# A change to a kernel

A Trainium2 kernel in raw Bass for eight cores. Each change is traced through the code before it is run; then its result is given, and at the end why.

## The inputs

From the reference program:

~~~python
kernel_name = 'mk_seq_postln_d1_jaxref_4096_8fc910'
def setup_inputs(seed: int = 0):
    np.random.seed(seed)
    _w = jnp.asarray
    def _L0_attn_setup():
        import jax, jax.numpy as jnp
        import numpy as np
        import math
        D_MODEL = 2048
        D_STATE = 16
        EXPAND = 2
        D_INNER = D_MODEL * EXPAND
        DT_RANK = math.ceil(D_MODEL / 16)
        BATCH, SEQ_LEN = (2, 512)
        key = jax.random.key(seed)
        ks = jax.random.split(key, 6)
        x = jax.random.normal(ks[0], (BATCH, SEQ_LEN, D_INNER), dtype=jnp.float32)
        A_log = jnp.log(jax.random.uniform(ks[1], (D_INNER, D_STATE), minval=0.5, maxval=16.0, dtype=jnp.float32))
        D = jnp.ones((D_INNER,), dtype=jnp.float32)
        x_proj_w = 0.02 * jax.random.normal(ks[2], (DT_RANK + 2 * D_STATE, D_INNER), dtype=jnp.float32)
        dt_init_std = DT_RANK ** (-0.5)
        dt_proj_w = jax.random.uniform(ks[3], (D_INNER, DT_RANK), minval=-dt_init_std, maxval=dt_init_std, dtype=jnp.float32)
        dt = jnp.exp(jax.random.uniform(ks[4], (D_INNER,), dtype=jnp.float32) * (math.log(0.1) - math.log(0.001)) + math.log(0.001))
        dt = jnp.clip(dt, 0.0001, None)
        dt_proj_b = dt + jnp.log(-jnp.expm1(-dt))
        return {'x': x, 'A_log': A_log, 'D': D, 'x_proj_w': x_proj_w, 'dt_proj_w': dt_proj_w, 'dt_proj_b': dt_proj_b}
    _L0_attn_in = _L0_attn_setup()
    def _L0_ffn_setup():
        import jax, jax.numpy as jnp
        import numpy as np
        QMAX = 127.0
        key = jax.random.key(seed)
        k1, k2 = jax.random.split(key)
        input_act = jax.random.normal(k1, (4, 2048, 4096), dtype=jnp.float32)
        weight = jax.random.normal(k2, (4096, 4096), dtype=jnp.float32) * 0.02
        return {'input_act': input_act, 'weight': weight}
    _L0_ffn_in = _L0_ffn_setup()
    _d = {
        "L0_attn_x": _L0_attn_in["x"],
        "L0_attn_A_log": _L0_attn_in["A_log"],
        "L0_attn_D": _L0_attn_in["D"],
        "L0_attn_x_proj_w": _L0_attn_in["x_proj_w"],
        "L0_attn_dt_proj_w": _L0_attn_in["dt_proj_w"],
        "L0_attn_dt_proj_b": _L0_attn_in["dt_proj_b"],
        "L0_ffn_weight": _L0_ffn_in["weight"],
    }
    _x0 = _d["L0_attn_x"]
    _d["L0_attn_x"] = jax.random.normal(jax.random.fold_in(jax.random.key(seed), 1), (4, 2048, 4096), dtype=_x0.dtype)
    del _x0
    return _d
~~~

## The kernel

This version passes the check below. Parts that the changes do not touch are left out, as marked.

~~~python
from contextlib import ExitStack
import numpy as np
import concourse.bass as bass
import concourse.mybir as mybir
from concourse.bass_utils import run_bass_kernel_spmd
F32 = mybir.dt.float32
BF16 = mybir.dt.bfloat16
F16 = mybir.dt.float16
AF = mybir.ActivationFunctionType
OP = mybir.AluOpType
AX = mybir.AxisListType
MAGIC = 1536.0
EPS = 1e-5
def _build(D, P, L, N, R):
    assert D == 4096 and P == 1024 and L == 1024 and N == 16 and R == 128
    T = P + L
    NT = D // 128
    G = NT * N
    NC8 = L // 128
    XP = R + 2 * N
    NB = D // 128
    NJ = D // 512
    nc = bass.Bass("TRN2", target_bir_lowering=False)
    def dram_in(name, shape, dt=F32):
        return nc.dram_tensor(name, shape, dt, kind="ExternalInput").ap()
    xT = dram_in("xT", [D, T])
    x_own = dram_in("x_own", [L, D])
    alog_in = dram_in("alog", [128, NT * N])
    dvec_in = dram_in("dvec", [128, NT])
    dtb_in = dram_in("dtb", [128, NT])
    xpw_in = dram_in("xpw", [128, NT * XP])
    dtw_in = dram_in("dtw", [R, D])
    W_in = dram_in("W", [D, D])
    identb_in = dram_in("identb", [128, 128], BF16)
# ... lines 35 to 41 stand in the diff
    es = ExitStack()
    with es:
        def sem(name):
# ... lines 45 to 51 stand in the diff
        l_ye = sem("l_ye")
        l_dst = [sem(f"l_dst{k}") for k in range(2)]
        l_W = [sem(f"l_W{k}") for k in range(2)]
        l_dch = [sem(f"l_dch{k}") for k in range(4)]
        l_rst = [sem(f"l_rst{k}") for k in range(4)]
# ... lines 57 to 81 stand in the diff
            return stack.enter_context(nc.psum_tensor(name, [128, cols], dt))
        identb = sb(es, "identb_sb", 128, BF16)
        identh = sb(es, "identh_sb", 128, F16)
        identf = sb(es, "identf_sb", 128)
        eps_sb = sb(es, "eps_sb", 1)
# ... lines 87 to 102 left out
        dtin = sb(esAD, "dtin", T, BF16)
        dtw16 = sb(esAD, "dtw16", D, BF16)
        A_sb = sb(esAD, "A_sb", G)
        dtb = sb(esAD, "dtb_sb", NT)
        dvec = sb(esAD, "dvec_sb", NT)
        esX = ExitStack()
        alog = sb(esX, "alog_sb", G)
        xwf = sb(esX, "xwf", NT * XP)
        xw16 = sb(esX, "xw16", NT * XP, BF16)
        dwf = sb(esX, "dwf", D)
        xld = [sb(esX, f"xld{k}", T) for k in range(4)]
        xb = [sb(esX, f"xb{k}", T, BF16) for k in range(4)]
        ps_dtin = pst(esX, "ps_dtin", T)
        ps_bc = pst(esX, "ps_bc", T)
# ... lines 117 to 147 stand in the diff
        xqT = sb(esF, "xqT", NT * L, BF16)
        slab = [sb(esF, f"slab{k}", NT * 512, BF16) for k in range(2)]
        Wn = [sb(esF, f"Wn{k}", D) for k in range(2)]
        ye = sb(esF, "ye", D, BF16)
        qb = [sb(esF, f"qb{k}", D, F16) for k in range(2)]
# ... lines 153 to 155 left out
        sqj = [sb(esF, f"sqj{k}", 512, BF16) for k in range(2)]
        ps_T = [pst(esF, f"ps_T{k}", 1024, F16) for k in range(2)]
        ps_F = [pst(esF, f"ps_F{k}", 512) for k in range(5)]
        ps_W = pst(esF, "ps_W", 512)
        esF.close()
# ... lines 161 to 174 stand in the diff
            return 2 * b + 1 if b < 4 else b + 8
        def kE(tt, grp):
            return 4 * sE(tt) + grp
        def kW(b, grp):
            return 4 * sW(b) + grp
        blk = es.enter_context(nc.Block())
        @blk.sync
        def _(sp):
# ... lines 183 to 185 left out
            sp.dma_start(out=dvec[:], in_=dvec_in[:]).then_inc(l_small, 16)
            sp.dma_start(out=identb[:], in_=identb_in[:]).then_inc(l_small, 16)
            sp.dma_start(out=identh[:], in_=identh_in[:]).then_inc(l_small, 16)
            sp.dma_start(out=identf[:], in_=identf_in[:]).then_inc(l_small, 16)
            for i in range(NT):
                k = i % 4
                if i >= 4:
                    if i % 2 == 0:
                        sp.wait_ge(v_xc, (i - 4) // 2 + 1)
                    else:
                        sp.wait_ge(a_xc, (i - 4) // 2 + 1)
# ... lines 197 to 234 stand in the diff
                    sp.wait_ge(a_q, tt - 1)
                sp.dma_start(out=xe[tt % 2], in_=x_own[tt * 128 : (tt + 1) * 128, :]).then_inc(l_xe[tt % 2], 16)
            def load_y(tt):
                if tt >= 1:
                    sp.wait_ge(v_z, tt)
                sp.dma_start(out=ye[:], in_=yT_hbm[tt * 128 : (tt + 1) * 128, :]).then_inc(l_ye, 16)
            def load_r(tt):
# ... lines 242 to 249 left out
                sp.dma_start(out=rl[tt % 4][:, 0 : D - 512],
                             in_=r_hbm[tt * 128 : (tt + 1) * 128, 0 : D - 512]).then_inc(l_rl[tt % 4], 16)
            load_x(0)
            sp.wait_ge(l_yst[0], 16 * (NT // 2))
            sp.wait_ge(l_yst[1], 16 * (NT // 2))
# ... lines 255 to 268 left out
        def _(pe):
            pe.wait_ge(v_xw, 1)
            for i in range(NT):
# ... lines 272 to 275 left out
                for c in range(T // 512):
                    pe.matmul(ps_dtin[:, c * 512 : (c + 1) * 512], xw16[:, i * XP : i * XP + R],
                              xb[i % 4][:, c * 512 : (c + 1) * 512], start=(i == 0), stop=(i == NT - 1))
                for c in range(T // 512):
                    mm = pe.matmul(ps_bc[0 : 2 * N, c * 512 : (c + 1) * 512],
                                   xw16[:, i * XP + R : (i + 1) * XP],
# ... lines 282 to 289 stand in the diff
                if i == 0 and c == 0:
                    pe.wait_ge(v_dtin, 1)
                    pe.wait_ge(a_dtin, 1)
                    pe.wait_ge(g_dw, 1)
                if 4 * i + c > 0:
# ... lines 295 to 348 stand in the diff
                if n == 0:
# ... lines 350 to 389 stand in the diff
                        pe.wait_ge(v_ev, k // 2)
                    else:
                        pe.wait_ge(a_ev, k // 2)
            def transpose_q(tt, grp):
# ... lines 394 to 397 left out
                for c in range(8):
                    o = (grp * 8 + c) * 128
                    mm = pe.matmul(ps_T[k % 2][:, c * 128 : (c + 1) * 128], qb[sE(tt) % 2][:, o : o + 128], identh[:],
                                   is_transpose=True, start=True, stop=True)
                mm.then_inc(p_T, 1)
            def transpose_W(b, grp):
# ... lines 404 to 407 left out
                for c in range(8):
                    o = (grp * 8 + c) * 128
                    mm = pe.matmul(ps_T[k % 2][:, c * 128 : (c + 1) * 128], qb[sW(b) % 2][:, o : o + 128], identh[:],
                                   is_transpose=True, start=True, stop=True)
                mm.then_inc(p_T, 1)
            def ffn(jg, tt):
# ... lines 414 to 423 left out
                for kt in range(NT):
                    mm = pe.matmul(ps_F[q % 5][:], xqT[:, kt * L + tt * 128 : kt * L + (tt + 1) * 128],
                                   slab[jg % 2][:, kt * 512 : (kt + 1) * 512], start=(kt == 0), stop=(kt == NT - 1))
                mm.then_inc(p_F, 1)
            def spread_scale(jg):
# ... lines 429 to 431 left out
                for c in range(4):
                    b = 4 * jg + c
                    mm = pe.matmul(ps_W[:, c * 128 : (c + 1) * 128], wsc[:, b : b + 1].to_broadcast([128, 128]),
                                   identf[:], is_transpose=True, start=True, stop=True)
                mm.then_inc(p_w, 1)
# ... lines 437 to 462 left out
        def _(act):
# ... lines 464 to 466 left out
            act.activation(alog[:], alog[:], AF.Exp).then_inc(a_A, 1)
            for i in range(1, NT, 2):
# ... lines 469 to 471 left out
                act.activation(xb[i % 4][:], xld[i % 4][:], AF.Copy).then_inc(a_xc, 1)
            act.wait_ge(p_xproj, NT)
            act.activation(dtin[:, 0:1024], ps_dtin[:, 0:1024], AF.Copy).then_inc(a_dtin, 1)
            def exp_dt(i, c):
                act.wait_ge(p_dtp, 4 * i + c + 1)
                if c % 2 == 0 and 2 * i + c // 2 > 0:
                    act.wait_ge(a_ln, 2 * i + c // 2)
                act.activation(ebuf[:, (c % 2) * 512 : (c % 2 + 1) * 512], ps_dt[:], AF.Exp,
                               bias=dtb[:, i : i + 1]).then_inc(a_exp, 1)
# ... lines 481 to 568 stand in the diff
                    act.wait_ge(p_T, 4 * (sE(tt) - 1))
                act.activation(qb[sE(tt) % 2][:].bitcast(BF16), xe[tt % 2], AF.Square,
                               accum_out=dssq[:, tt : tt + 1]).then_inc(a_ssq, 1)
                act.wait_ge(a_ssq, tt + 1)
                act.activation(dlnv[:, tt : tt + 1], dssq[:, tt : tt + 1], AF.Ln, scale=1.0 / D,
                               bias=eps_sb[:]).then_inc(a_rs, 1)
                act.wait_ge(a_rs, 2 * tt + 1)
                act.activation(drstd[:, tt : tt + 1], dlnv[:, tt : tt + 1], AF.Exp, scale=-0.5).then_inc(a_rs, 1)
            def quant_x(tt):
                act.wait_ge(v_qs, tt + 1)
                act.activation(qb[sE(tt) % 2][:], xe[tt % 2], AF.Copy, scale=dqs[:, tt : tt + 1],
                               bias=MAGIC).then_inc(a_q, 1)
            def quant_W(b):
# ... lines 582 to 584 left out
                act.activation(qb[sW(b) % 2][:], Wn[b % 2][:], AF.Copy, scale=wqs[:, b : b + 1],
                               bias=MAGIC).then_inc(a_wq, 1)
# ... lines 587 to 590 left out
            def evac_q(tt, grp):
                k = kE(tt, grp)
                act.wait_ge(p_T, k + 1)
                dst = bass.AP(xqT, grp * 8 * L + tt * 128, [[NT * L, 128], [L, 8], [1, 128]])
                act.activation(dst, ps_T[k % 2][:].rearrange("p (a b) -> p a b", b=128), AF.Copy,
                               bias=-MAGIC).then_inc(a_ev, 1)
            def evac_W(b, grp):
# ... lines 598 to 602 left out
                dst = bass.AP(slab[(b // 4) % 2], grp * 8 * 512 + (b % 4) * 128, [[NT * 512, 128], [512, 8], [1, 128]])
                act.activation(dst, ps_T[k % 2][:].rearrange("p (a b) -> p a b", b=128), AF.Copy,
                               bias=-MAGIC).then_inc(a_ev, 1)
            def scale_rows(jg):
# ... lines 607 to 609 left out
                act.activation(wscR[jg % 2][:], ps_W[:], AF.Copy).then_inc(a_wr, 1)
            def square_r(q):
                jg, tt = divmod(q, NC8)
# ... lines 613 to 615 left out
                src = rl[tt % 4][:, D - 512 : D] if jg == NJ - 1 else dch[q % 4][:]
                act.activation(sqj[q % 2][:], src, AF.Square, accum_out=rssq[:, q : q + 1]).then_inc(a_sq, 1)
            def final_scale(tt):
                f = tt * 8
                act.wait_ge(v_var, tt + 1)
                act.activation(fst[:, f + 4 : f + 5], fst[:, f + 3 : f + 4], AF.Ln, bias=eps_sb[:]).then_inc(a_fr, 1)
                act.wait_ge(a_fr, 2 * tt + 1)
                act.activation(fst[:, f + 5 : f + 6], fst[:, f + 4 : f + 5], AF.Exp, scale=-0.5).then_inc(a_fr, 1)
# ... lines 624 to 626 left out
            act.wait_ge(g_eps, 1)
# ... lines 628 to 670 left out
        def _(v):
            tiny = [0]
            def step(ins):
                ins.then_inc(v_tiny, 1)
# ... lines 675 to 679 left out
            v.tensor_scalar_mul(A_sb[:], alog[:], -1.0).then_inc(v_A, 1)
# ... lines 681 to 684 left out
                v.tensor_copy(xb[i % 4][:], xld[i % 4][:]).then_inc(v_xc, 1)
            v.wait_ge(p_xproj, NT)
            v.wait_ge(g_dw, 1)
            v.wait_ge(a_A, 1)
# ... lines 689 to 736 stand in the diff
                nc.vector.scalar_tensor_tensor(xe[tt % 2], xe[tt % 2], 1.0, ye[:], OP.mult, OP.add,
                                               accum_out=zsum[:, tt : tt + 1]).then_inc(v_z, 1)
                v.wait_ge(v_z, tt + 1)
                v.tensor_scalar_mul(nmean[:, tt : tt + 1], zsum[:, tt : tt + 1], -1.0 / D).then_inc(v_nm, 1)
            def absmax_d(tt):
                v.wait_ge(g_d, tt + 1)
# ... lines 743 to 747 left out
            def act_scale(tt):
                v.wait_ge(a_rs, 2 * tt + 2)
                nc.vector.scalar_tensor_tensor(asc[:, tt : tt + 1], damax[:, tt : tt + 1], 1.0 / 127.0,
                                               drstd[:, tt : tt + 1], OP.mult, OP.mult).then_inc(v_asc, 1)
# ... lines 752 to 759 left out
            def evac_q(tt, grp):
                k = kE(tt, grp)
                v.wait_ge(p_T, k + 1)
                dst = bass.AP(xqT, grp * 8 * L + tt * 128, [[NT * L, 128], [L, 8], [1, 128]])
                v.tensor_scalar_add(dst, ps_T[k % 2][:].rearrange("p (a b) -> p a b", b=128),
                                    -MAGIC).then_inc(v_ev, 1)
            def evac_W(b, grp):
# ... lines 767 to 771 left out
                dst = bass.AP(slab[(b // 4) % 2], grp * 8 * 512 + (b % 4) * 128, [[NT * 512, 128], [512, 8], [1, 128]])
                v.tensor_scalar_add(dst, ps_T[k % 2][:].rearrange("p (a b) -> p a b", b=128),
                                    -MAGIC).then_inc(v_ev, 1)
            def ffn_out(q):
                jg, tt = divmod(q, NC8)
# ... lines 777 to 781 left out
                nc.vector.scalar_tensor_tensor(o16[q % 2][:], ps_F[q % 5][:], asc[:, tt : tt + 1], wscR[jg % 2][:],
                                               OP.mult, OP.mult).then_inc(v_fo, 1)
                v.wait_ge(l_dch[q % 4], 16 * (q // 4 + 1))
                v.wait_ge(v_fo, q + 1)
                dst = dch[q % 4][:]
                if jg == NJ - 1:
                    dst = rl[tt % 4][:, D - 512 : D]
# ... lines 789 to 794 left out
                nc.vector.scalar_tensor_tensor(dst, dch[q % 4][:], drstd[:, tt : tt + 1], o16[q % 2][:],
                                               OP.mult, OP.add, accum_out=rsum[:, q : q + 1]).then_inc(v_r, 1)
            def final_stats(tt):
# ... lines 798 to 800 left out
                step(v.reduce_sum(fst[:, f : f + 1], bass.AP(rsum, tt, [[NC8 * NJ, 128], [NC8, NJ]]), axis=AX.X))
                step(v.tensor_scalar_mul(fst[:, f : f + 1], fst[:, f : f + 1], 1.0 / D))
                step(v.reduce_sum(fst[:, f + 1 : f + 2], bass.AP(rssq, tt, [[NC8 * NJ, 128], [NC8, NJ]]), axis=AX.X))
                step(v.tensor_tensor(fst[:, f + 2 : f + 3], fst[:, f : f + 1], fst[:, f : f + 1], OP.mult))
                nc.vector.scalar_tensor_tensor(fst[:, f + 3 : f + 4], fst[:, f + 1 : f + 2], 1.0 / D,
                                               fst[:, f + 2 : f + 3], OP.mult, OP.subtract).then_inc(v_var, 1)
            def final_norm(tt):
# ... lines 808 to 810 left out
                v.tensor_scalar(rl[tt % 4], rl[tt % 4], fst[:, f : f + 1], fst[:, f + 5 : f + 6],
                                OP.subtract, OP.mult).then_inc(v_n, 1)
# ... lines 813 to 858 left out
            final_norm(NC8 - 2)
            final_norm(NC8 - 1)
        @blk.gpsimd
        def _(g_):
# ... lines 863 to 904 stand in the diff
                g_.wait_ge(g_d, tt + 1)
                g_.dma_start(out=d_hbm[tt * 128 : (tt + 1) * 128, :], in_=xe[tt % 2]).then_inc(l_dst[tt % 2], 16)
            def load_dch(q):
                jg, tt = divmod(q, NC8)
                if q - 4 >= NC8 * (NJ - 1):
                    g_.wait_ge(v_r, q - 3)
                elif q >= 4:
                    g_.wait_ge(l_rst[q % 4], 16 * (q // 4))
                    g_.wait_ge(a_sq, q - 3)
                g_.wait_ge(l_dst[tt % 2], 16 * (tt // 2 + 1))
                g_.dma_start(out=dch[q % 4][:],
                             in_=bass.AP(d_hbm.tensor, tt * 128 * D + jg * 512, [[D, 128], [1, 512]])
                             ).then_inc(l_dch[q % 4], 16)
            def store_r(q):
                jg, tt = divmod(q, NC8)
                g_.wait_ge(v_r, q + 1)
                g_.dma_start(out=bass.AP(r_hbm.tensor, tt * 128 * D + jg * 512, [[D, 128], [1, 512]]),
# ... lines 922 to 938 left out
def kernel(L0_attn_x, L0_attn_A_log, L0_attn_D, L0_attn_x_proj_w,
# ... lines 940 to 944 left out
    N = A_log.shape[1]
    R = np.asarray(L0_attn_dt_proj_w).shape[1]
    P = Tfull // 2
    L = Tfull // 2
    NT = Dm // 128
    key = (Dm, P, L, N, R)
    if key not in _NC_CACHE:
        _NC_CACHE[key] = _build(Dm, P, L, N, R)
# ... lines 953 to 957 left out
    dvec = by_tile(L0_attn_D)
    dtb = by_tile(L0_attn_dt_proj_b)
    xpw = by_tile(np.asarray(L0_attn_x_proj_w, np.float32).T)
    dtw = np.ascontiguousarray(np.asarray(L0_attn_dt_proj_w, np.float32).T)
    Wm = np.ascontiguousarray(np.asarray(L0_ffn_weight, np.float32))
    identb = np.eye(128, dtype=np.float32).astype(ml_dtypes.bfloat16)
    identh = np.eye(128, dtype=np.float16)
    identf = np.eye(128, dtype=np.float32)
    in_maps = []
    for c in range(8):
        b, h = c // 2, c % 2
        xT = np.zeros((Dm, P + L), np.float32)
        if h == 1:
            xT[:, 0:P] = x[b, 0:P].T
        xT[:, P:] = x[b, h * L : (h + 1) * L].T
        in_maps.append({
            "xT": xT, "x_own": np.ascontiguousarray(x[b, h * L : (h + 1) * L]),
            "alog": alog, "dvec": dvec, "dtb": dtb, "xpw": xpw, "dtw": dtw, "W": Wm,
            "identb": identb, "identh": identh, "identf": identf,
# ... lines 977 to 979 left out
    for c in range(8):
        b, h = c // 2, c % 2
        out[b, h * L : (h + 1) * L] = res.results[c]["out"]
    return out
~~~

## The check

Each version is built for the chip and then run in the instruction-level simulator with its race detector on. The run must end, and the outputs must be finite and agree with the reference within bounds. A version can fail by a data race, a semaphore race, a deadlock, NaN or inf, wrong values, a read of memory that it has not written, or a refusal by the build. The simulator fills memory that was never written with NaN and refuses most reads of bytes that still belong to an earlier tile. The race detector takes semaphore waits and drains, with what follows from them, as order. Queue order serves between TensorE's matmuls and transposes, except in the row-tile case below; on another engine it does not order a compute instruction's write after an earlier compute instruction's read, whatever the distance. It also counts as data races, when nothing orders them, two engines on one PSUM bank and 32-partition quadrant, reads included; two matmuls from different row tiles of one tiling mode into one bank and quadrant; and two Pool instructions in which different Q7 cores both read or both write the same 16 partitions, the cores being counted from each operand's start partition. A wait on an engine's compute instruction covers its earlier compute instructions. Most reads of SBUF or PSUM bytes last written under another tensor's name are refused, padding included.

## Change 1, to the kernel above

~~~diff
--- before.py
+++ after.py
@@ -35,7 +35,6 @@
     identh_in = dram_in("identh", [128, 128], F16)
     identf_in = dram_in("identf", [128, 128])
     out_hbm = nc.dram_tensor("out", [L, D], F32, kind="ExternalOutput").ap()
-    c_hbm = nc.dram_tensor("c_st", [N, L], BF16).ap()
     yT_hbm = nc.dram_tensor("yT_st", [L, D], BF16).ap()
     d_hbm = nc.dram_tensor("d_st", [L, D], F32).ap()
     r_hbm = nc.dram_tensor("r_st", [L, D], F32).ap()
@@ -45,7 +44,9 @@
             return es.enter_context(nc.semaphore(name))
         l_small, l_xw, l_dw = sem("l_small"), sem("l_xw"), sem("l_dw")
         l_x = [sem(f"l_x{k}") for k in range(4)]
-        l_cst, l_C = sem("l_cst"), sem("l_C")
+        l_w = [sem(f"l_w{k}") for k in range(5)]
+        l_h = [sem(f"l_h{k}") for k in range(6)]
+        l_u = sem("l_u")
         l_xt = [sem(f"l_xt{k}") for k in range(2)]
         l_yst = [sem(f"l_yst{k}") for k in range(2)]
         l_xe = [sem(f"l_xe{k}") for k in range(2)]
@@ -57,25 +58,24 @@
         l_rl = [sem(f"l_rl{k}") for k in range(4)]
         l_out = [sem(f"l_out{k}") for k in range(4)]
         p_xproj, p_bt = sem("p_xproj"), sem("p_bt")
-        p_dtp, p_tr = sem("p_dtp"), sem("p_tr")
-        p_P, p_O, p_ns = sem("p_P"), sem("p_O"), sem("p_ns")
+        p_dtp, p_c, p_O, p_y = sem("p_dtp"), sem("p_c"), sem("p_O"), sem("p_y")
         p_T, p_F, p_w = sem("p_T"), sem("p_F"), sem("p_w")
         v_xw, v_xc, v_A, v_bc, v_dtin = sem("v_xw"), sem("v_xc"), sem("v_A"), sem("v_bc"), sem("v_dtin")
-        v_BT, v_dg = sem("v_BT"), sem("v_dg")
-        v_R, v_P, v_O = sem("v_R"), sem("v_P"), sem("v_O")
+        v_BT, v_dg, v_dD = sem("v_BT"), sem("v_dg"), sem("v_dD")
+        v_R, v_c, v_O = sem("v_R"), sem("v_c"), sem("v_O")
         v_z, v_nm, v_am, v_qs = sem("v_z"), sem("v_nm"), sem("v_am"), sem("v_qs")
         v_wam, v_wqs, v_ev = sem("v_wam"), sem("v_wqs"), sem("v_ev")
         v_tiny = sem("v_tiny")
         v_asc, v_fo, v_r = sem("v_asc"), sem("v_fo"), sem("v_r")
         v_var, v_n = sem("v_var"), sem("v_n")
         a_A, a_xc, a_dtin = sem("a_A"), sem("a_xc"), sem("a_dtin")
-        a_exp, a_ln, a_dd = sem("a_exp"), sem("a_ln"), sem("a_dd")
-        a_E, a_dA, a_y, a_tr = sem("a_E"), sem("a_dA"), sem("a_y"), sem("a_tr")
+        a_exp, a_ln = sem("a_exp"), sem("a_ln")
+        a_E, a_dA, a_y = sem("a_E"), sem("a_dA"), sem("a_y")
         a_ssq, a_rs, a_q = sem("a_ssq"), sem("a_rs"), sem("a_q")
         a_wr = sem("a_wr")
         a_wq, a_ev, a_sq, a_fr = sem("a_wq"), sem("a_ev"), sem("a_sq"), sem("a_fr")
-        g_dw, g_u, g_x, g_c = sem("g_dw"), sem("g_u"), sem("g_x"), sem("g_c")
-        g_dg, g_d, g_eps = sem("g_dg"), sem("g_d"), sem("g_eps")
+        g_dw, g_up, g_uo, g_x, g_w = sem("g_dw"), sem("g_up"), sem("g_uo"), sem("g_x"), sem("g_w")
+        g_d, g_eps = sem("g_d"), sem("g_eps")
         def sb(stack, name, cols, dt=F32, parts=128):
             return stack.enter_context(nc.sbuf_tensor(name, [parts, cols], dt))
         def pst(stack, name, cols, dt=F32):
@@ -117,31 +117,31 @@
         esX.close()
         esD = ExitStack()
         bcS = sb(esD, "bcS", T, BF16, 32)
-        BT = sb(esD, "BT", 2 * NC8 * 32)
-        diagP = sb(esD, "diagP", N * NC8 * 128, BF16)
-        diagO = sb(esD, "diagO", N * NC8 * 128, BF16)
-        Crep = sb(esD, "Crep", N * L, BF16)
+        BT = sb(esD, "BT", 2 * NC8 * 32, BF16)
+        diagB = sb(esD, "diagB", N * NC8 * 128, BF16)
+        diagC = sb(esD, "diagC", N * NC8 * 128, BF16)
         ones = sb(esD, "ones", P, BF16)
         xt = [sb(esD, f"xt{k}", T) for k in range(2)]
         ebuf = sb(esD, "ebuf", 1024)
-        dts = [sb(esD, f"dts{k}", T) for k in range(2)]
+        dts = [sb(esD, f"dts{k}", T) for k in range(3)]
         tot = [sb(esD, f"tot{k}", 1) for k in range(2)]
-        ubuf = sb(esD, "ubuf", T, BF16)
-        uT = [sb(esD, f"uT{k}", T, BF16) for k in range(2)]
+        up = [sb(esD, f"up{k}", P, BF16) for k in range(2)]
+        uo = sb(esD, "uo", L, BF16)
+        uT = [sb(esD, f"uT{k}", L, BF16) for k in range(2)]
         x16 = [sb(esD, f"x16{k}", L, BF16) for k in range(2)]
         dD = [sb(esD, f"dD{k}", 128, BF16) for k in range(2)]
         Er = [sb(esD, f"Er{k}", P, BF16) for k in range(3)]
+        wr = [sb(esD, f"wr{k}", P, BF16) for k in range(5)]
+        wT = [sb(esD, f"wT{k}", P, BF16) for k in range(5)]
         dAr = [sb(esD, f"dAr{k}", L, BF16) for k in range(3)]
-        hr = [sb(esD, f"hr{k}", L, BF16) for k in range(3)]
-        gr = [sb(esD, f"gr{k}", L, BF16) for k in range(3)]
+        hr = [sb(esD, f"hr{k}", L, BF16) for k in range(6)]
+        hT = [sb(esD, f"hT{k}", L, BF16) for k in range(6)]
         carry = sb(esD, "carry", 2 * N)
-        y16 = sb(esD, "y16", L, BF16)
         yT16 = [sb(esD, f"yT16{k}", L, BF16) for k in range(2)]
-        ps_P = pst(esD, "ps_P", P)
-        ps_O = pst(esD, "ps_O", L)
+        ps_O = [pst(esD, f"ps_O{k}", L) for k in range(2)]
         ps_y = pst(esD, "ps_y", L)
         ps_dt = pst(esD, "ps_dt", 512)
-        ps_tr = pst(esD, "ps_tr", 1024, BF16)
+        ps_c = pst(esD, "ps_c", 512)
         esD.close()
         esAD.close()
         esF = ExitStack()
@@ -161,14 +161,10 @@
         xe = [slab[1][:, k * 2 * D : (k + 1) * 2 * D].bitcast(F32) for k in range(2)]
         rl = [Wn[k][:] for k in range(2)]
         rl += [slab[0][:, k * 2 * D : (k + 1) * 2 * D].bitcast(F32) for k in range(2)]
-        tr_at = {("u", 0, 0): 0, ("u", 0, 1): 1}
-        for i in range(NT):
-            if i >= 1:
-                tr_at[("y", i - 1)] = len(tr_at)
-            if i + 1 < NT:
-                tr_at[("u", i + 1, 0)] = len(tr_at)
-                tr_at[("u", i + 1, 1)] = len(tr_at)
-        tr_at[("y", NT - 1)] = len(tr_at)
+        PL = N + 5
+        y_at = {}
+        for k in range(G):
+            y_at.setdefault(k - k % N + max(k % N + 3, 5 + (k % N) // 2), []).append(k)
         def sE(tt):
             return 2 * tt if tt < 4 else tt + 4
         def sW(b):
@@ -197,38 +193,53 @@
                 sp.dma_start(out=xld[k][:], in_=xT[i * 128 : (i + 1) * 128, :]).then_inc(l_x[k], 16)
                 if i == 3:
                     sp.dma_start(out=dwf[:], in_=dtw_in[:]).then_inc(l_dw, 16)
-            sp.wait_ge(v_bc, 1)
-            sp.dma_start(out=c_hbm[:], in_=bcS[N : 2 * N, P:T]).then_inc(l_cst, 16)
             sp.wait_ge(p_xproj, NT)
             sp.wait_ge(g_dw, 1)
             for i in range(2):
                 sp.dma_start(out=xt[i][:], in_=xT[i * 128 : (i + 1) * 128, :]).then_inc(l_xt[i], 16)
-            sp.wait_ge(l_cst, 16)
-            for q in range(4):
+            def by_piece(t):
+                return t[:].rearrange("p (c d) -> p c d", d=128)
+            def turn_u(i):
+                sp.wait_ge(g_uo, i + 1)
+                if i >= 2:
+                    sp.wait_ge(p_O, N * (i - 1))
+                sp.dma_start(out=by_piece(uT[i % 2]), in_=uo[:], transpose=True).then_inc(l_u, 16)
+            def turn_w(p):
+                sp.wait_ge(g_w, p + 1)
+                if p >= 5:
+                    sp.wait_ge(p_c, p - 4)
+                sp.dma_start(out=by_piece(wT[p % 5]), in_=wr[p % 5][:], transpose=True).then_inc(l_w[p % 5], 16)
+            def turn_h(g):
+                sp.wait_ge(v_O, g + 1)
+                if g >= 6:
+                    sp.wait_ge(p_y, g - 5)
+                sp.dma_start(out=by_piece(hT[g % 6]), in_=hr[g % 6][:], transpose=True).then_inc(l_h[g % 6], 16)
+            def store_y(i):
+                sp.wait_ge(a_y, i + 1)
                 sp.dma_start(
-                    out=Crep[:, q * 4 * L : (q + 1) * 4 * L],
-                    in_=bass.AP(c_hbm.tensor, q * 4 * L, [[0, 128], [1, 4 * L]]),
-                ).then_inc(l_C, 16)
-            for i in range(NT):
-                if i + 2 < NT:
-                    sp.wait_ge(g_x, i + 1)
-                    sp.dma_start(out=xt[i % 2][:],
-                                 in_=xT[(i + 2) * 128 : (i + 3) * 128, :]).then_inc(l_xt[i % 2], 16)
-                if i >= 1:
-                    sp.wait_ge(a_tr, tr_at[("y", i - 1)] + 1)
-                    sp.dma_start(
-                        out=bass.AP(yT_hbm.tensor, (i - 1) * 128, [[D, 128], [128 * D, NC8], [1, 128]]),
-                        in_=yT16[(i - 1) % 2][:],
-                    ).then_inc(l_yst[(i - 1) % 2], 16)
-            i = NT - 1
-            sp.wait_ge(a_tr, tr_at[("y", i)] + 1)
-            sp.dma_start(
-                out=bass.AP(yT_hbm.tensor, i * 128, [[D, 128], [128 * D, NC8], [1, 128]]),
-                in_=yT16[i % 2][:],
-            ).then_inc(l_yst[i % 2], 16)
-            sp.wait_ge(v_O, G)
-            sp.wait_ge(g_c, G)
-            sp.wait_ge(p_ns, G)
+                    out=bass.AP(yT_hbm.tensor, i * 128, [[D, 128], [128 * D, NC8], [1, 128]]),
+                    in_=yT16[i % 2][:],
+                ).then_inc(l_yst[i % 2], 16)
+            turn_u(0)
+            for p in range(PL):
+                turn_w(p)
+            sp.wait_ge(g_x, 1)
+            sp.dma_start(out=xt[0][:], in_=xT[2 * 128 : 3 * 128, :]).then_inc(l_xt[0], 16)
+            for g in range(G):
+                i, n = divmod(g, N)
+                if g + PL < G:
+                    turn_w(g + PL)
+                turn_h(g)
+                if n == 6 and i >= 1:
+                    store_y(i - 1)
+                if n == 8 and i + 1 < NT:
+                    turn_u(i + 1)
+                if n == 9 and i + 3 < NT:
+                    sp.wait_ge(g_x, i + 2)
+                    sp.dma_start(out=xt[(i + 3) % 2][:],
+                                 in_=xT[(i + 3) * 128 : (i + 4) * 128, :]).then_inc(l_xt[(i + 3) % 2], 16)
+            store_y(NT - 1)
+            sp.wait_ge(a_y, NT)
             def load_x(tt):
                 if tt >= 2:
                     sp.wait_ge(l_dst[tt % 2], 16 * (tt // 2))
@@ -282,8 +293,9 @@
                                    xb[i % 4][:, c * 512 : (c + 1) * 512], start=(i == 0), stop=(i == NT - 1))
                 mm.then_inc(p_xproj, 1)
             pe.wait_ge(v_bc, 1)
+            ps_bt = ps_c[:].bitcast(BF16)
             for c in range(2 * NC8):
-                mm = pe.matmul(ps_tr[:, c * 32 : (c + 1) * 32], bcS[:, c * 128 : (c + 1) * 128],
+                mm = pe.matmul(ps_bt[:, c * 32 : (c + 1) * 32], bcS[:, c * 128 : (c + 1) * 128],
                                identb[0:32, 0:32], is_transpose=True, start=True, stop=True)
             mm.then_inc(p_bt, 1)
             def dt_proj(i, c):
@@ -295,54 +307,30 @@
                     pe.wait_ge(a_exp, 4 * i + c)
                 pe.matmul(ps_dt[:], dtw16[:, i * 128 : (i + 1) * 128], dtin[:, c * 512 : (c + 1) * 512],
                           start=True, stop=True).then_inc(p_dtp, 1)
-            def transpose_u(i, half):
-                at = tr_at[("u", i, half)]
-                if at == 0:
+            def last_state(p):
+                i, n = divmod(p, N)
+                if p == 0:
                     pe.wait_ge(v_BT, 1)
-                else:
-                    pe.wait_ge(a_tr, at)
-                pe.wait_ge(g_u, 2 * i + half + 1)
+                if n == 0 and i >= 2:
+                    pe.wait_ge(v_c, i - 1)
+                pe.wait_ge(l_w[p % 5], 16 * (p // 5 + 1))
+                o = (i % 2) * N + n
                 for c in range(NC8):
-                    mm = pe.matmul(ps_tr[:, c * 128 : (c + 1) * 128],
-                                   ubuf[:, half * P + c * 128 : half * P + (c + 1) * 128], identb[:],
-                                   is_transpose=True, start=True, stop=True)
-                mm.then_inc(p_tr, 1)
-            def transpose_y(i):
-                pe.wait_ge(a_tr, tr_at[("y", i)])
-                pe.wait_ge(a_y, i + 1)
-                for c in range(NC8):
-                    mm = pe.matmul(ps_tr[:, c * 128 : (c + 1) * 128], y16[:, c * 128 : (c + 1) * 128],
-                                   identb[:], is_transpose=True, start=True, stop=True)
-                mm.then_inc(p_tr, 1)
-            def dbx_prefix(g):
+                    mm = pe.matmul(ps_c[:, o : o + 1], wT[p % 5][:, c * 128 : (c + 1) * 128],
+                                   BT[:, c * 32 + n : c * 32 + n + 1], start=(c == 0), stop=(c == NC8 - 1))
+                mm.then_inc(p_c, 1)
+            def scan_input(g):
                 i, n = divmod(g, N)
                 if n == 0:
-                    pe.wait_ge(a_tr, tr_at[("u", i, 0)] + 1)
+                    pe.wait_ge(l_u, 16 * (i + 1))
                 if i == 0:
-                    pe.wait_ge(v_dg, n + 1)
-                if g >= 1:
-                    pe.wait_ge(v_P, g)
+                    pe.wait_ge(v_dg, 2 * n + 1)
+                if g >= 2:
+                    pe.wait_ge(v_O, g - 1)
                 for c in range(NC8):
                     o = (n * NC8 + c) * 128
-                    mm = pe.matmul(ps_P[:, c * 128 : (c + 1) * 128], uT[i % 2][:, c * 128 : (c + 1) * 128],
-                                   diagP[:, o : o + 128], start=True, stop=True)
-                mm.then_inc(p_P, 1)
-            def dbx_own(g):
-                i, n = divmod(g, N)
-                if n == 0:
-                    pe.wait_ge(a_tr, tr_at[("u", i, 1)] + 1)
-                if i == 0:
-                    if n < 8:
-                        pe.wait_ge(v_dg, N + n + 1)
-                    else:
-                        pe.wait_ge(g_dg, n - 7)
-                if g >= 1:
-                    pe.wait_ge(v_O, g)
-                for c in range(NC8):
-                    o = (n * NC8 + c) * 128
-                    mm = pe.matmul(ps_O[:, c * 128 : (c + 1) * 128],
-                                   uT[i % 2][:, P + c * 128 : P + (c + 1) * 128],
-                                   diagO[:, o : o + 128], start=True, stop=True)
+                    mm = pe.matmul(ps_O[g % 2][:, c * 128 : (c + 1) * 128], uT[i % 2][:, c * 128 : (c + 1) * 128],
+                                   diagB[:, o : o + 128], start=True, stop=True)
                 mm.then_inc(p_O, 1)
             def sum_states(g):
                 i, n = divmod(g, N)
@@ -350,40 +338,36 @@
                     if i >= 1:
                         pe.wait_ge(a_y, i)
                     pe.wait_ge(g_x, i + 1)
-                    pe.wait_ge(a_dd, i + 1)
-                    for c in range(L // 512):
-                        pe.matmul(ps_y[:, c * 512 : (c + 1) * 512], dD[i % 2][:],
-                                  x16[i % 2][:, c * 512 : (c + 1) * 512], start=True, stop=False)
-                pe.wait_ge(g_c, g + 1)
-                for c in range(L // 512):
-                    mm = pe.matmul(ps_y[:, c * 512 : (c + 1) * 512], identb[:],
-                                   gr[g % 3][:, c * 512 : (c + 1) * 512], start=False, stop=(n == N - 1))
-                mm.then_inc(p_ns, 1)
+                    pe.wait_ge(v_dD, i + 1)
+                    for c in range(NC8):
+                        pe.matmul(ps_y[:, c * 128 : (c + 1) * 128], x16[i % 2][:, c * 128 : (c + 1) * 128],
+                                  dD[i % 2][:], start=(c % 4 == 0), stop=False)
+                if i == 0:
+                    pe.wait_ge(v_dg, 2 * n + 2)
+                pe.wait_ge(l_h[g % 6], 16 * (g // 6 + 1))
+                for c in range(NC8):
+                    o = (n * NC8 + c) * 128
+                    mm = pe.matmul(ps_y[:, c * 128 : (c + 1) * 128], diagC[:, o : o + 128],
+                                   hT[g % 6][:, c * 128 : (c + 1) * 128], start=False, stop=(n == N - 1))
+                mm.then_inc(p_y, 1)
             for c in range(4):
                 dt_proj(0, c)
-            transpose_u(0, 0)
-            transpose_u(0, 1)
-            dbx_prefix(0)
-            for g in range(G):
+            for c in range(4):
+                dt_proj(1, c)
+            for p in range(PL - 3):
+                last_state(p)
+            scan_input(0)
+            for g in range(G + 3):
                 i, n = divmod(g, N)
                 if g + 1 < G:
-                    dbx_prefix(g + 1)
-                dbx_own(g)
-                if g >= 2:
-                    sum_states(g - 2)
-                if i + 1 < NT:
-                    if n in (1, 3, 5, 7):
-                        dt_proj(i + 1, n // 2)
-                    if n == 9:
-                        transpose_u(i + 1, 0)
-                    if n == 12:
-                        transpose_u(i + 1, 1)
-                if n == 6 and i >= 1:
-                    transpose_y(i - 1)
-            sum_states(G - 2)
-            sum_states(G - 1)
-            transpose_y(NT - 1)
-            pe.wait_ge(a_tr, len(tr_at))
+                    scan_input(g + 1)
+                if g + PL - 3 < G:
+                    last_state(g + PL - 3)
+                for k in y_at.get(g, []):
+                    sum_states(k)
+                if i + 2 < NT and n in (0, 1, 4, 5):
+                    dt_proj(i + 2, (0, 1, 4, 5).index(n))
+            pe.wait_ge(a_y, NT)
             def free_T(k):
                 if k >= 2:
                     if k % 2 == 0:
@@ -481,88 +465,72 @@
             def ln_dt(i, half):
                 act.wait_ge(a_exp, 4 * i + 2 * half + 2)
                 if half == 0:
-                    act.activation(dts[i % 2][:, 0:P], ebuf[:], AF.Ln, bias=1.0,
+                    if i >= 2:
+                        act.wait_ge(v_R, i - 1)
+                    if i >= 3:
+                        act.wait_ge(a_E, N * (i - 2))
+                    act.activation(dts[i % 3][:, 0:P], ebuf[:], AF.Ln, bias=1.0,
                                    accum_out=tot[i % 2][:]).then_inc(a_ln, 1)
                 else:
-                    act.activation(dts[i % 2][:, P:T], ebuf[:], AF.Ln, bias=1.0).then_inc(a_ln, 1)
-            def diag_D(i):
-                if i >= 2:
-                    act.wait_ge(p_ns, N * (i - 2) + 1)
-                act.activation(dD[i % 2][:], identb[:], AF.Copy, scale=dvec[:, i : i + 1]).then_inc(a_dd, 1)
-            def evac_u(i, half):
-                act.wait_ge(p_tr, tr_at[("u", i, half)] + 1)
-                if i >= 2:
-                    if half == 0:
-                        act.wait_ge(p_P, N * (i - 1))
-                    else:
-                        act.wait_ge(p_O, N * (i - 1))
-                act.activation(uT[i % 2][:, half * P : (half + 1) * P], ps_tr[:], AF.Copy).then_inc(a_tr, 1)
-            def evac_y(i):
-                act.wait_ge(p_ns, N * (i + 1))
-                if i >= 1:
-                    act.wait_ge(p_tr, tr_at[("y", i - 1)] + 1)
-                act.activation(y16[:], ps_y[:], AF.Copy).then_inc(a_y, 1)
-            def evac_yT(i):
-                act.wait_ge(p_tr, tr_at[("y", i)] + 1)
-                if i >= 2:
-                    act.wait_ge(l_yst[i % 2], 16 * (i // 2))
-                act.activation(yT16[i % 2][:], ps_tr[:], AF.Copy).then_inc(a_tr, 1)
-            def decay_prefix(g):
-                i, n = divmod(g, N)
+                    if i >= 3:
+                        act.wait_ge(a_dA, N * (i - 2))
+                        act.wait_ge(g_uo, i - 2)
+                    act.activation(dts[i % 3][:, P:T], ebuf[:], AF.Ln, bias=1.0).then_inc(a_ln, 1)
+            def prepare(i):
+                exp_dt(i, 0)
+                exp_dt(i, 1)
+                ln_dt(i, 0)
+                exp_dt(i, 2)
+                exp_dt(i, 3)
+                ln_dt(i, 1)
+            def decay_prefix(p):
+                i, n = divmod(p, N)
                 if n == 0:
                     act.wait_ge(v_R, i + 1)
-                if g >= 3:
-                    act.wait_ge(v_P, g - 2)
-                act.activation(Er[g % 3][:], dts[i % 2][:, 0:P], AF.Exp,
-                               scale=A_sb[:, g : g + 1]).then_inc(a_E, 1)
+                if p >= 3:
+                    act.wait_ge(g_w, p - 2)
+                act.activation(Er[p % 3][:], dts[i % 3][:, 0:P], AF.Exp,
+                               scale=A_sb[:, p : p + 1]).then_inc(a_E, 1)
             def decay_own(g):
                 i, n = divmod(g, N)
                 if n == 0:
                     act.wait_ge(a_ln, 2 * i + 2)
                 if g >= 3:
                     act.wait_ge(v_O, g - 2)
-                act.activation(dAr[g % 3][:], dts[i % 2][:, P:T], AF.Exp,
+                act.activation(dAr[g % 3][:], dts[i % 3][:, P:T], AF.Exp,
                                scale=A_sb[:, g : g + 1]).then_inc(a_dA, 1)
+            def evac_y(i):
+                act.wait_ge(p_y, N * (i + 1))
+                if i >= 2:
+                    act.wait_ge(l_yst[i % 2], 16 * (i // 2))
+                act.activation(yT16[i % 2][:], ps_y[:], AF.Copy).then_inc(a_y, 1)
             act.wait_ge(v_dtin, 1)
             act.wait_ge(g_dw, 1)
             act.wait_ge(v_A, 1)
-            exp_dt(0, 0)
-            exp_dt(0, 1)
-            ln_dt(0, 0)
-            exp_dt(0, 2)
-            exp_dt(0, 3)
-            ln_dt(0, 1)
-            diag_D(0)
-            evac_u(0, 0)
-            evac_u(0, 1)
-            decay_prefix(0)
-            decay_prefix(1)
+            prepare(0)
+            for p in range(5):
+                decay_prefix(p)
+            prepare(1)
+            for p in range(5, PL):
+                decay_prefix(p)
             decay_own(0)
+            decay_own(1)
             for g in range(G):
                 i, n = divmod(g, N)
                 if g + 2 < G:
-                    decay_prefix(g + 2)
-                if g + 1 < G:
-                    decay_own(g + 1)
-                if i >= 1 and n == 2:
+                    decay_own(g + 2)
+                if g + PL < G:
+                    decay_prefix(g + PL)
+                if i >= 1 and n == 4:
                     evac_y(i - 1)
-                if i >= 1 and n == 7:
-                    evac_yT(i - 1)
-                if i + 1 < NT:
-                    if n in (2, 4, 6, 8):
-                        exp_dt(i + 1, n // 2 - 1)
-                    if n == 4:
-                        ln_dt(i + 1, 0)
-                    if n == 8:
-                        ln_dt(i + 1, 1)
-                    if n == 10:
-                        evac_u(i + 1, 0)
-                    if n == 11:
-                        diag_D(i + 1)
-                    if n == 13:
-                        evac_u(i + 1, 1)
+                if i + 2 < NT:
+                    if n in (1, 2, 5, 6):
+                        exp_dt(i + 2, (1, 2, 5, 6).index(n))
+                    if n == 3:
+                        ln_dt(i + 2, 0)
+                    if n == 7:
+                        ln_dt(i + 2, 1)
             evac_y(NT - 1)
-            evac_yT(NT - 1)
             def row_scale(tt):
                 act.wait_ge(g_d, tt + 1)
                 if sE(tt) >= 2:
@@ -689,48 +657,58 @@
             v.tensor_copy(bcS[:], ps_bc[0:32, :]).then_inc(v_bc, 1)
             v.tensor_copy(dtin[:, 1024:T], ps_dtin[:, 1024:T]).then_inc(v_dtin, 1)
             v.wait_ge(p_bt, 1)
-            v.tensor_copy(BT[:], ps_tr[:, 0:512]).then_inc(v_BT, 1)
-            v.wait_ge(v_BT, 1)
+            v.tensor_copy(BT[:], ps_c[:].bitcast(BF16)[:, 0:512]).then_inc(v_BT, 1)
             v.memset(ones[:], 1.0)
-            for n in range(N):
-                for c in range(NC8):
-                    o = (n * NC8 + c) * 128
-                    ins = v.tensor_scalar_mul(diagP[:, o : o + 128], identb[:], BT[:, c * 32 + n : c * 32 + n + 1])
-                ins.then_inc(v_dg, 1)
-            for n in range(8):
-                for c in range(NC8):
-                    o = (n * NC8 + c) * 128
-                    k = (NC8 + c) * 32 + n
-                    ins = v.tensor_scalar_mul(diagO[:, o : o + 128], identb[:], BT[:, k : k + 1])
-                ins.then_inc(v_dg, 1)
             def reverse_sum(i):
                 v.wait_ge(a_ln, 2 * i + 1)
-                v.wait_ge(g_u, 2 * i + 1)
-                nc.vector.tensor_tensor_scan(dts[i % 2][:, 0:P], ones[:], dts[i % 2][:, 0:P], tot[i % 2][:],
+                v.wait_ge(g_up, i + 1)
+                nc.vector.tensor_tensor_scan(dts[i % 3][:, 0:P], ones[:], dts[i % 3][:, 0:P], tot[i % 2][:],
                                              OP.mult, OP.subtract).then_inc(v_R, 1)
-            def last_state(g):
-                v.wait_ge(a_E, g + 1)
-                v.wait_ge(p_P, g + 1)
-                nc.vector.scalar_tensor_tensor(Er[g % 3][:], Er[g % 3][:], 1.0, ps_P[:], OP.mult, OP.mult,
-                                               accum_out=carry[:, g % 32 : g % 32 + 1]).then_inc(v_P, 1)
+            def diagonals(n):
+                eye = bass.AP(identb, 0, [[128, 128], [0, NC8], [1, 128]])
+                for k, dst in ((n, diagB), (N + n, diagC)):
+                    col = bass.AP(BT, NC8 * 32 + k, [[2 * NC8 * 32, 128], [32, NC8], [0, 128]])
+                    v.tensor_tensor(dst[:, n * L : (n + 1) * L].rearrange("p (c t) -> p c t", t=128), eye, col,
+                                    OP.mult).then_inc(v_dg, 1)
+            def diag_D(i):
+                if i >= 2:
+                    v.wait_ge(p_y, N * (i - 2) + 1)
+                v.tensor_scalar_mul(dD[i % 2][:], identb[:], dvec[:, i : i + 1]).then_inc(v_dD, 1)
+            def take_carry(i):
+                v.wait_ge(p_c, N * (i + 1))
+                if i >= 2:
+                    v.wait_ge(v_O, N * (i - 1))
+                o = (i % 2) * N
+                v.tensor_copy(carry[:, o : o + N], ps_c[:, o : o + N]).then_inc(v_c, 1)
             def scan(g):
+                i, n = divmod(g, N)
                 v.wait_ge(a_dA, g + 1)
                 v.wait_ge(p_O, g + 1)
-                if g >= 3:
-                    v.wait_ge(g_c, g - 2)
-                v.wait_ge(v_P, g + 1)
-                nc.vector.tensor_tensor_scan(hr[g % 3][:], dAr[g % 3][:], ps_O[:], carry[:, g % 32 : g % 32 + 1],
+                if g >= 6:
+                    v.wait_ge(l_h[g % 6], 16 * (g // 6))
+                if n == 0:
+                    v.wait_ge(v_c, i + 1)
+                o = g % (2 * N)
+                nc.vector.tensor_tensor_scan(hr[g % 6][:], dAr[g % 3][:], ps_O[g % 2][:], carry[:, o : o + 1],
                                              OP.mult, OP.add).then_inc(v_O, 1)
-            v.wait_ge(v_dg, N + 8)
+            v.wait_ge(v_BT, 1)
             reverse_sum(0)
-            last_state(0)
+            for n in range(12):
+                diagonals(n)
+            reverse_sum(1)
+            for n in range(12, N):
+                diagonals(n)
+            diag_D(0)
+            take_carry(0)
             for g in range(G):
                 i, n = divmod(g, N)
-                if g + 1 < G:
-                    last_state(g + 1)
                 scan(g)
-                if n == 8 and i + 1 < NT:
-                    reverse_sum(i + 1)
+                if n == 8 and i + 2 < NT:
+                    reverse_sum(i + 2)
+                if n == 10 and i + 1 < NT:
+                    diag_D(i + 1)
+                if n == 15 and i + 1 < NT:
+                    take_carry(i + 1)
             def add_y(tt):
                 v.wait_ge(l_xe[tt % 2], 16 * (tt // 2 + 1))
                 v.wait_ge(l_ye, 16 * (tt + 1))
@@ -863,42 +841,47 @@
             g_.memset(eps_sb[:], EPS).then_inc(g_eps, 1)
             g_.wait_ge(l_dw, 16)
             g_.tensor_copy(dtw16[:], dwf[:]).then_inc(g_dw, 1)
-            def make_u(i, half):
-                g_.wait_ge(a_ln, 2 * i + half + 1)
-                if half == 0:
-                    g_.wait_ge(l_xt[i % 2], 16 * (i // 2 + 1))
+            def prefix_u(i):
+                g_.wait_ge(a_ln, 2 * i + 1)
+                g_.wait_ge(l_xt[i % 2], 16 * (i // 2 + 1))
+                if i >= 2:
+                    g_.wait_ge(g_w, N * (i - 1))
+                g_.tensor_tensor(up[i % 2][:], dts[i % 3][:, 0:P], xt[i % 2][:, 0:P], OP.mult).then_inc(g_up, 1)
+            def own_u(i):
+                g_.wait_ge(a_ln, 2 * i + 2)
                 if i >= 1:
-                    g_.wait_ge(p_tr, tr_at[("u", i - 1, half)] + 1)
-                g_.tensor_tensor(ubuf[:, half * P : (half + 1) * P], dts[i % 2][:, half * P : (half + 1) * P],
-                                 xt[i % 2][:, half * P : (half + 1) * P], OP.mult).then_inc(g_u, 1)
+                    g_.wait_ge(l_u, 16 * i)
+                g_.tensor_tensor(uo[:], dts[i % 3][:, P:T], xt[i % 2][:, P:T], OP.mult).then_inc(g_uo, 1)
             def cast_x(i):
                 if i >= 2:
-                    g_.wait_ge(p_ns, N * (i - 2) + 1)
+                    g_.wait_ge(p_y, N * (i - 2) + 1)
                 g_.tensor_copy(x16[i % 2][:], xt[i % 2][:, P:T]).then_inc(g_x, 1)
-            make_u(0, 0)
-            make_u(0, 1)
+            def weigh(p):
+                i, n = divmod(p, N)
+                g_.wait_ge(a_E, p + 1)
+                if n == 0:
+                    g_.wait_ge(g_up, i + 1)
+                if p >= 5:
+                    g_.wait_ge(l_w[p % 5], 16 * (p // 5))
+                g_.tensor_tensor(wr[p % 5][:], Er[p % 3][:], up[i % 2][:], OP.mult).then_inc(g_w, 1)
+            prefix_u(0)
+            own_u(0)
+            for p in range(5):
+                weigh(p)
+            prefix_u(1)
             cast_x(0)
-            g_.wait_ge(v_BT, 1)
-            for n in range(8, N):
-                for c in range(NC8):
-                    o = (n * NC8 + c) * 128
-                    k = (NC8 + c) * 32 + n
-                    ins = g_.tensor_scalar(diagO[:, o : o + 128], identb[:], BT[:, k : k + 1], 1.0, OP.mult, OP.mult)
-                ins.then_inc(g_dg, 1)
-            g_.wait_ge(l_C, 64)
+            for p in range(5, PL):
+                weigh(p)
             for g in range(G):
                 i, n = divmod(g, N)
-                g_.wait_ge(v_O, g + 1)
-                if g >= 3:
-                    g_.wait_ge(p_ns, g - 2)
-                g_.tensor_tensor(gr[g % 3][:], hr[g % 3][:], Crep[:, n * L : (n + 1) * L], OP.mult).then_inc(g_c, 1)
-                if i + 1 < NT:
-                    if n == 5:
-                        make_u(i + 1, 0)
-                    if n == 9:
-                        make_u(i + 1, 1)
-                    if n == 10:
-                        cast_x(i + 1)
+                if g + PL < G:
+                    weigh(g + PL)
+                if n == 4 and i + 2 < NT:
+                    prefix_u(i + 2)
+                if n == 6 and i + 1 < NT:
+                    own_u(i + 1)
+                if n == 7 and i + 1 < NT:
+                    cast_x(i + 1)
             def centre(tt):
                 g_.wait_ge(v_nm, tt + 1)
                 g_.tensor_scalar(xe[tt % 2], xe[tt % 2], 1.0, nmean[:, tt : tt + 1], OP.mult, OP.add).then_inc(g_d, 1)
~~~

### Trace

Step 1. The diff, in order.
- `c_hbm` is dropped. `l_cst`/`l_C` become `l_w[5]`, `l_h[6]`, `l_u`. New counters are `p_c`, `p_y`, `v_c`, `v_dD`, `g_up`, `g_uo`, `g_w`; the `*_tr`, `p_P`, `v_P`, `g_c`, `g_dg` counters go.
- Buffers: BT becomes bf16, and diagB/diagC, 3 dts, up, uo, wr/wT (5 each), hr/hT (6 each) appear. PSUM holds ps_O[2], ps_y, ps_dt, ps_c.
- `PL` = 21 and `y_at` replace `tr_at`.
- SP: DMA transposes turn_u/turn_w/turn_h, y stores, xt reloads.
- PE: BT transposes into `ps_bt`, then last_state, scan_input and sum_states with swapped operands.
- ACT: dts[i % 3], prefix decays 21 ahead, evac_y straight into yT16.
- Vector: diagonals, diag_D, take_carry, scan, reverse_sum.
- Pool: prefix_u, own_u, cast_x, weigh.

Step 2. Space. PSUM: ps_O 2 x 4 KiB is 4 banks, ps_y 2, ps_dt 1, ps_c 1, total 8. SBUF, esD in bytes: bcS 4096, BT 1024, diags 65536, ones 2048, xt 16384, ebuf 4096, dts 24576, tot 8, up 4096, uo 2048, uT 4096, x16 4096, dD 512, Er 6144, wr+wT 20480, dAr 6144, hr+hT 24576, carry 128, yT16 4096, which is 194184. The printed part of esAD adds 14592 and the four constants 1028, giving 209804. The Trainium skill's SBUF page leaves about 208 KiB. That leaves about 3,000 for the tensors of lines 87 to 102, which are left out, so the total cannot be completed. By the same sum the old esD was 191112, so growth is 3072. Open, a small risk.

Step 3. Operand legality. `transpose=True` is issued on SP only, 2-byte, 128 partitions, into SBUF, so there is one transposing stream. `wT[p % 5]` viewed [128, 8, 128] receives `wr` [128, 1024], eight 128x128 blocks. Pool operands up, uo, wr, Er, dts, xt are all SBUF. diagonals read identb with step 0 and BT with row 2*8*32 = 512, matching BT's width. `ps_c[:].bitcast(BF16)` has 1024 columns and 512 are used. All legal as printed.

Step 4. Is the accumulation in ps_y right with `start=(c % 4 == 0)`? c=0 clears bank 0's bits and writes columns 0-127; c=1..3 find clear bits and overwrite; c=4 does the same for the second bank. By the bits, the states then add. Orientation: x16 chunk transposed times dD gives [time, channel], and diagC times hT also gives [time, channel]. evac_y needs no transpose. The orientations agree.

Step 5. Is last_state's carry right? wT is [time, channel]; the product with the BT column n over c=0..7 sums the prefix into ps_c column `(i % 2) * N + n`. Each group ends before the next starts, so clearing the bank's bits hurts no open group, and finished data stays. Fine.

Step 6. Start-up progress. turn_w(20) needs p_c 16 and g_w 21. weigh(16) needs a_E 17, which needs v_R 2; reverse_sum(1) needs a_ln 3 and g_up 2. prefix_u(1) follows weigh(4), and prepare(1) follows decay_prefix(4). PE issues dt_proj(1, c) before any last_state, and its waits are on a_exp. PE runs last_state 0 to 17 first; p=17 needs turn_w(17), thus p_c 13. No cycle.

Step 7. Middle trips. y_at puts k=0,1 at 5, k=2,3 at 6, k=4 at 7, k=15 at 18, and for the last tile k=G-1 at G+2, the last trip of `range(G + 3)`. scan(12) needs l_h[0] 32, from turn_h(6), which needs p_y 1, issued at PE trip 5. Of the scans, that trip needs only v_O 5, through scan_input(6). p=48 at PE trip 30 waits v_c 2, from Vector after scan(15). Progress holds.

Step 8. Slot reuse. hr: scan(g) waits l_h of turn_h(g-6). hT: turn_h waits p_y g-5. wr: weigh waits l_w for p-5. wT: turn_w waits p_c p-4. uo: own_u waits l_u 16*i. xt reload waits g_x, and cast_x follows both u products on Pool. dts[0] for tile 3 waits a_E 16 and v_R 2, and its own half waits a_dA 16 and g_uo 1. Each of these slots closes.

Step 9. ps_c is one bank used by PE and Vector. The BT copy is ordered: last_state(0) has `pe.wait_ge(v_BT, 1)`. Then take_carry(0): `v.wait_ge(p_c, N * (i + 1))`, i.e. p_c 16, followed by `v.tensor_copy(carry[:, o : o + N], ps_c[:, o : o + N])`, reading columns 0-15 on all partitions. What may PE do at that point? Its start-up loop continues with last_state(16) and (17), writing columns 16 and 17 of the same bank and the same quadrants. The guard is `if n == 0 and i >= 2: pe.wait_ge(v_c, i - 1)`, and p=16 has i=1, so it is skipped.

Step 10. Does another chain order them? last_state(16) waits `l_w[1]` for 64. turn_w(16) waits g_w 17 and p_c 12; weigh(16) waits a_E 17; decay_prefix(16) waits v_R 2. v_R 2 stems from reverse_sum(1), which Vector issues before `take_carry(0)`. Nothing includes v_c 1. Conversely take_carry(0) waits only for p_c 16, which does not cover last_state(16). Neither direction is ordered.

Step 11. Does it recur? take_carry(1), after scan(15), waits p_c 32 and reads columns 16-31. scan(15)'s wait p_O 16 covers scan_input(15), issued at PE trip 14 before last_state(32). last_state(32) waits v_c 1 and last_state(33) adds no wait on v_c; v_c 2 is demanded only at p=48. So every tile repeats it: the guard protects columns, while the PSUM page asks for guarding by bank and quadrant.

Step 12. Other shared banks. ps_O[g % 2] is separate banks per parity and scan_input waits v_O g-1; ps_y waits a_y i at n=0, and evac_y waits p_y 16*(i+1); ps_dt alternates on p_dtp and a_exp. These close.

Step 13. Weighing. The ps_c overlap has no order on any schedule, and its columns being disjoint does not excuse it. It comes before the first scan. The unfinished space total could bring a refusal earlier but is unlikely. The forecast is a data race between PE's last_state(16) and Vector's take_carry(0) on the ps_c bank.

Verdict before the run: it fails with a data race (chance of passing: 5 in 100).

### Result

The version failed with a data race.

~~~text
RaceCondition: Single-core race (core 0)
READ(ones) without proper synchronization with prior op WRITE(ones) which is DVE instruction #22, but this READ is only synchronized with DVE instructions through #21.
Prior Instruction I-25504 : DVE Memset out=[dt.bfloat16@ones_set:[[1024, 128], [1, 1024]]] mode=Const constant=16256 
Current Instruction I-25508 : DVE TensorScalarPtr out=[dt.float32@dts0_set:[[2048, 128], [1, 1024]]] in=[dt.bfloat16@ones_set:[[1024, 128], [1, 1024]], dt.float32@tot0_set:[[1, 128], [1, 1]], dt.float32@dts0_set:[[2048, 128], [1, 1024]]] op0=AluOpType.mult reverse0=False op1=AluOpType.subtract reverse1=False apply_transpose=False is_tensor_scalar_addr=False is_scalar_tensor_tensor=True is_tensor_tensor_scan=True negate_second_output=False  update:S[v_R]++1
~~~

## Why change 1 failed

Another version passed the same check. Against the failing version:

~~~diff
--- before.py
+++ after.py
@@ -162,7 +162,9 @@
         rl = [Wn[k][:] for k in range(2)]
         rl += [slab[0][:, k * 2 * D : (k + 1) * 2 * D].bitcast(F32) for k in range(2)]
         PL = N + 5
-        y_at = {}
+        y_at, c_at = {}, {}
+        for p in range(PL - 3, G):
+            c_at.setdefault(p - PL + 3 + (p % N == 0), []).append(p)
         for k in range(G):
             y_at.setdefault(k - k % N + max(k % N + 3, 5 + (k % N) // 2), []).append(k)
         def sE(tt):
@@ -311,8 +313,8 @@
                 i, n = divmod(p, N)
                 if p == 0:
                     pe.wait_ge(v_BT, 1)
-                if n == 0 and i >= 2:
-                    pe.wait_ge(v_c, i - 1)
+                if n == 0 and i >= 1:
+                    pe.wait_ge(v_c, i)
                 pe.wait_ge(l_w[p % 5], 16 * (p // 5 + 1))
                 o = (i % 2) * N + n
                 for c in range(NC8):
@@ -348,7 +350,8 @@
                 for c in range(NC8):
                     o = (n * NC8 + c) * 128
                     mm = pe.matmul(ps_y[:, c * 128 : (c + 1) * 128], diagC[:, o : o + 128],
-                                   hT[g % 6][:, c * 128 : (c + 1) * 128], start=False, stop=(n == N - 1))
+                                   hT[g % 6][:, c * 128 : (c + 1) * 128], start=False,
+                                   stop=(n == N - 1 and c % 4 == 3))
                 mm.then_inc(p_y, 1)
             for c in range(4):
                 dt_proj(0, c)
@@ -361,8 +364,8 @@
                 i, n = divmod(g, N)
                 if g + 1 < G:
                     scan_input(g + 1)
-                if g + PL - 3 < G:
-                    last_state(g + PL - 3)
+                for p in c_at.get(g, []):
+                    last_state(p)
                 for k in y_at.get(g, []):
                     sum_states(k)
                 if i + 2 < NT and n in (0, 1, 4, 5):
@@ -657,8 +660,8 @@
             v.tensor_copy(bcS[:], ps_bc[0:32, :]).then_inc(v_bc, 1)
             v.tensor_copy(dtin[:, 1024:T], ps_dtin[:, 1024:T]).then_inc(v_dtin, 1)
             v.wait_ge(p_bt, 1)
+            v.memset(ones[:], 1.0)
             v.tensor_copy(BT[:], ps_c[:].bitcast(BF16)[:, 0:512]).then_inc(v_BT, 1)
-            v.memset(ones[:], 1.0)
             def reverse_sum(i):
                 v.wait_ge(a_ln, 2 * i + 1)
                 v.wait_ge(g_up, i + 1)
@@ -707,7 +710,7 @@
                     reverse_sum(i + 2)
                 if n == 10 and i + 1 < NT:
                     diag_D(i + 1)
-                if n == 15 and i + 1 < NT:
+                if n == 13 and i + 1 < NT:
                     take_carry(i + 1)
             def add_y(tt):
                 v.wait_ge(l_xe[tt % 2], 16 * (tt // 2 + 1))
~~~

The race is inside the Vector queue. `v.tensor_copy(BT[:], ...)` carries `.then_inc(v_BT, 1)`, and `v.memset(ones[:], 1.0)` follows it with no increment. Then comes `v.wait_ge(v_BT, 1)`, and `reverse_sum(0)` reads `ones`. The wait reaches DVE #21, likely the BT copy, while the message puts the memset at #22. The waits on `a_ln` and `g_up` bring in nothing that follows the memset.

In the kernel before, `v.wait_ge(v_dg, N + 8)` preceded `reverse_sum(0)`. Its diagonal instructions came after the memset, so the wait covered it. The change moved `reverse_sum(0)` ahead of the diagonals and dropped that wait.

The repair puts the memset before the BT copy, so `v_BT` covers it. That is a cure.

The rule comes from the message and the stated check: queue order alone does not order this read after the write. The Trainium skill's VectorE page also says that DRAIN does not make a same-engine read-after-write safe. Harm on a chip is not run: the scan also waits for ACT and Pool work, which may outlast the memset, but nothing guarantees it.

The trace in hindsight. The forecast was right, but by a wrong cause: steps 9 to 11 decided it on `ps_c`, and no step traced `ones`.

Step 13, "a data race between PE's last_state(16) and Vector's take_carry(0)", is not the reported pair, which is the memset and scan of `ones`, met earlier.

Step 11, "every tile repeats it", is false: `take_carry(31)` waits for `p_c` 512, all of them, so 31 of 32 carry reads are exposed.

The `ps_c` overlap stands by the code but is not run. The passing version lacks it: `pe.wait_ge(v_c, i)` for `i >= 1` holds `last_state(16)` until `take_carry(0)` is done.

The result settles step 2's space doubt, which rested on left-out lines: the build went through.

To carry over. When a change drops a wait or moves a reader earlier on VectorE, check that the remaining semaphore wait covers every earlier write it reads, including a memset issued after the increment being waited on.
